# A change to a kernel

A Trainium2 kernel in raw Bass for eight cores. Each change is traced through the code before it is run; then its result is given, and at the end why.

## The inputs

From the reference program:

~~~python
kernel_name = 'mk_seq_postln_d1_jaxref_2048_a02b2d'
def setup_inputs(seed: int = 0):
    np.random.seed(seed)
    _w = jnp.asarray
    def _L0_attn_setup():
        import jax, jax.numpy as jnp
        import numpy as np
        B, S, D, H = (4, 2048, 2048, 16)
        DH = D // H
        key = jax.random.key(seed)
        ks = jax.random.split(key, 11)
        p = 0.02
        return {'x': jax.random.normal(ks[0], (B, S, D), jnp.float32), 'Wq': jax.random.normal(ks[1], (D, D), jnp.float32) * p, 'bq': jax.random.normal(ks[2], (D,), jnp.float32) * p, 'Wk': jax.random.normal(ks[3], (D, D), jnp.float32) * p, 'bk': jax.random.normal(ks[4], (D,), jnp.float32) * p, 'Wv': jax.random.normal(ks[5], (D, D), jnp.float32) * p, 'bv': jax.random.normal(ks[6], (D,), jnp.float32) * p, 'Wo': jax.random.normal(ks[7], (D, D), jnp.float32) * p, 'bo': jax.random.normal(ks[8], (D,), jnp.float32) * p, 'spiral_weight': jax.random.normal(ks[9], (H,), jnp.float32), 'helix_rotation': jax.random.normal(ks[10], (D,), jnp.float32)}
    _L0_attn_in = _L0_attn_setup()
    def _L0_ffn_setup():
        import jax, jax.numpy as jnp
        import numpy as np
        L, N, E, H, K = (2048, 8, 2048, 8192, 8)
        key = jax.random.key(seed)
        ks = jax.random.split(key, 6)
        return {'x': jax.random.normal(ks[0], (L, N, E), dtype=jnp.float32), 'proj1': jax.random.normal(ks[1], (H, E), dtype=jnp.float32) * 0.02, 'proj1_bias': jax.random.normal(ks[2], (H,), dtype=jnp.float32) * 0.02, 'proj2': jax.random.normal(ks[3], (E, H), dtype=jnp.float32) * 0.02, 'proj2_bias': jax.random.normal(ks[4], (E,), dtype=jnp.float32) * 0.02, 'gate_w': jax.random.normal(ks[5], (E, K), dtype=jnp.float32)}
    _L0_ffn_in = _L0_ffn_setup()
    _d = {
        "L0_attn_x": _L0_attn_in["x"],
        "L0_attn_Wq": _L0_attn_in["Wq"],
        "L0_attn_bq": _L0_attn_in["bq"],
        "L0_attn_Wk": _L0_attn_in["Wk"],
        "L0_attn_bk": _L0_attn_in["bk"],
        "L0_attn_Wv": _L0_attn_in["Wv"],
        "L0_attn_bv": _L0_attn_in["bv"],
        "L0_attn_Wo": _L0_attn_in["Wo"],
        "L0_attn_bo": _L0_attn_in["bo"],
        "L0_attn_spiral_weight": _L0_attn_in["spiral_weight"],
        "L0_attn_helix_rotation": _L0_attn_in["helix_rotation"],
        "L0_ffn_proj1": _L0_ffn_in["proj1"],
        "L0_ffn_proj1_bias": _L0_ffn_in["proj1_bias"],
        "L0_ffn_proj2": _L0_ffn_in["proj2"],
        "L0_ffn_proj2_bias": _L0_ffn_in["proj2_bias"],
        "L0_ffn_gate_w": _L0_ffn_in["gate_w"],
    }
    _x0 = _d["L0_attn_x"]
    _d["L0_attn_x"] = jax.random.normal(jax.random.fold_in(jax.random.key(seed), 1), (4, 2048, 2048), dtype=_x0.dtype)
    del _x0
    return _d
~~~

## The kernel

This version passes the check below. Parts that the changes do not touch are left out, as marked.

~~~python
import contextlib
import math
import numpy as np
import ml_dtypes
import concourse.bass as bass
import concourse.mybir as mybir
from concourse.bass_utils import run_bass_kernel_spmd
F32 = mybir.dt.float32
BF16 = mybir.dt.bfloat16
AF = mybir.ActivationFunctionType
ALU = mybir.AluOpType
AX = mybir.AxisListType
BF = ml_dtypes.bfloat16
PI = math.pi
RSQRT_DH = 1.0 / math.sqrt(128.0)
EPS = 1e-5
NRING = 6
G_Q, G_K, G_V, G_P1, G_P2 = 0, 16, 32, 48, 112
def ring(g):
    return g % NRING
def ring_full(g):
    return 16 * (g // NRING + 1)
WO_DONE = [(1, 2, 3, 4)] * 2 + [(3, 4, 1, 2)] + [(1, 2, 3, 4)] * 5
def build():
    nc = bass.Bass("TRN2", target_bir_lowering=False)
    xt = nc.dram_tensor("xt", [2048, 2048], F32, kind="ExternalInput").ap()
    xn = nc.dram_tensor("xn", [1024, 2048], F32, kind="ExternalInput").ap()
    wqt = nc.dram_tensor("wqt", [16, 128, 2048], F32, kind="ExternalInput").ap()
    wkt = nc.dram_tensor("wkt", [16, 128, 2048], F32, kind="ExternalInput").ap()
    wvt = nc.dram_tensor("wvt", [16, 128, 2048], F32, kind="ExternalInput").ap()
    won = nc.dram_tensor("won", [16, 128, 2048], F32, kind="ExternalInput").ap()
    p1t = nc.dram_tensor("p1t", [64, 128, 2048], F32, kind="ExternalInput").ap()
    p2n = nc.dram_tensor("p2n", [4, 16, 128, 2048], F32, kind="ExternalInput").ap()
    bq2 = nc.dram_tensor("bq2", [128, 16], F32, kind="ExternalInput").ap()
    bk2 = nc.dram_tensor("bk2", [128, 16], F32, kind="ExternalInput").ap()
    bv2 = nc.dram_tensor("bv2", [128, 16], F32, kind="ExternalInput").ap()
    bor = nc.dram_tensor("bor", [1, 2048], F32, kind="ExternalInput").ap()
    b2r = nc.dram_tensor("b2r", [1, 2048], F32, kind="ExternalInput").ap()
    b1b = nc.dram_tensor("b1b", [128, 64], F32, kind="ExternalInput").ap()
    helix2 = nc.dram_tensor("helix2", [128, 16], F32, kind="ExternalInput").ap()
    spiralr = nc.dram_tensor("spiralr", [1, 16], F32, kind="ExternalInput").ap()
    ones_sq = nc.dram_tensor("ones_sq", [128, 128], BF16, kind="ExternalInput").ap()
    ident = nc.dram_tensor("ident", [128, 128], BF16, kind="ExternalInput").ap()
    ones1f = nc.dram_tensor("ones1f", [1, 128], F32, kind="ExternalInput").ap()
    k_scr = nc.dram_tensor("k_scr", [2048, 2048], BF16, kind="Internal").ap()
    v_scr = nc.dram_tensor("v_scr", [16, 2048, 128], BF16, kind="Internal").ap()
    x1_scr = nc.dram_tensor("x1_scr", [1024, 2048], F32, kind="Internal").ap()
    r2_scr = nc.dram_tensor("r2_scr", [1024, 512], F32, kind="Internal").ap()
    out = nc.dram_tensor("out", [1024, 2048], F32, kind="ExternalOutput").ap()
    with contextlib.ExitStack() as ctx:
        def sbuf(name, shape, dt, **kw):
            return ctx.enter_context(nc.sbuf_tensor(name, shape, dt, **kw))
        def sem(name):
            return ctx.enter_context(nc.semaphore(name))
        H = sbuf("H", [128, 65536], BF16, is_transpose_dest=True)
        X = sbuf("X", [128, 16384], BF16)
        wslab = [sbuf(f"wslab_{i}", [128, 2048], BF16) for i in range(NRING)]
        b2_bc = sbuf("b2_bc", [128, 2048], F32)
        bo_bc = sbuf("bo_bc", [128, 2048], F32)
        ident_sb = sbuf("ident_sb", [128, 128], BF16)
        ln_st = [sbuf(f"ln_st{i}", [128, 24], F32) for i in range(8)]
        ln_mv = [sbuf(f"ln_mv{i}", [128, 2], F32) for i in range(8)]
        ln_sd = [sbuf(f"ln_sd{i}", [128, 1], F32) for i in range(8)]
        ln_rs = [sbuf(f"ln_rs{i}", [128, 1], F32) for i in range(8)]
        ln_nm = [sbuf(f"ln_nm{i}", [128, 1], F32) for i in range(8)]
# ... lines 66 to 72 left out
        tmp_f = X[:, 10240:12288].bitcast(F32)
        wo_sb = ([H[:, 32768 + i * 2048:32768 + (i + 1) * 2048] for i in range(7)]
                 + [pool16[i] for i in range(9)])
        xb = [H[:, 18432 + i * 4096:18432 + (i + 1) * 4096].bitcast(F32)
              for i in range(2)]
        x1bf = [H[:, 26624 + i * 2048:26624 + (i + 1) * 2048] for i in range(2)]
        hid = [H[:, i * 1024:(i + 1) * 1024] for i in range(64)]
        x1ld = [bo_bc[:, i * 512:(i + 1) * 512] for i in range(4)]
        r2 = [[H[:, i * 1024:(i + 1) * 1024].bitcast(F32) for i in range(8)],
              [X[:, i * 1024:(i + 1) * 1024].bitcast(F32) for i in range(8)],
              [X[:, 8192 + i * 1024:9216 + i * 1024].bitcast(F32) for i in range(8)],
              [H[:, 8192 + i * 1024:9216 + i * 1024].bitcast(F32) for i in range(8)]]
# ... lines 85 to 104 left out
        ps = ctx.enter_context(nc.psum_tensor("ps", [128, 4096], F32))
        psA, psB2, psC = ps[:, 0:2048], ps[:, 2048:3072], ps[:, 3072:4096]
        bank = [ps[:, i * 512:(i + 1) * 512] for i in range(8)]
        denraw = stage2[0].bitcast(F32)
        avraw = stage2[1].bitcast(F32)
        s_bias = sem("s_bias")
        s_xt = [sem(f"s_xt{i}") for i in range(16)]
        s_w = [sem(f"s_w{i}") for i in range(NRING)]
        s_kst = [sem("s_kst0"), sem("s_kst1")]
        s_vst = [sem("s_vst0"), sem("s_vst1")]
        s_vt = [sem(f"s_vt{i}") for i in range(16)]
        s_kh = [sem("s_kh0"), sem("s_kh1")]
        s_wo = [sem(f"s_wo{i}") for i in range(16)]
        s_xb = [sem("s_xb0"), sem("s_xb1")]
        s_x1w = [sem("s_x1w0"), sem("s_x1w1")]
        s_x1r = [sem(f"s_x1r{i}") for i in range(4)]
        s_r2w = [sem(f"s_r2w{i}") for i in range(4)]
        s_r2r = sem("s_r2r")
        s_out = sem("s_out")
        pe_spiral, pe_q, pe_qn = sem("pe_spiral"), sem("pe_q"), sem("pe_qn")
        pe_k, pe_kn, pe_negb = sem("pe_k"), sem("pe_kn"), sem("pe_negb")
        pe_v, pe_sc, pe_av = sem("pe_v"), sem("pe_sc"), sem("pe_av")
        pe_wo, pe_wod, pe_tr = sem("pe_wo"), sem("pe_wod"), sem("pe_tr")
        pe_f1, pe_p2, pe_f2 = sem("pe_f1"), sem("pe_p2"), sem("pe_f2")
        a_trig, a_q, a_qsq = sem("a_trig"), sem("a_q"), sem("a_qsq")
        a_k, a_ksq, a_bnd = sem("a_k"), sem("a_ksq"), sem("a_bnd")
        a_negb, a_v, a_exp = sem("a_negb"), sem("a_v"), sem("a_exp")
        a_den, a_sd1, a_x1 = sem("a_den"), sem("a_sd1"), sem("a_x1")
        a_xt, a_gelu, a_sd2 = sem("a_xt"), sem("a_gelu"), sem("a_sd2")
        a_out = sem("a_out")
        d_trig, d_const, d_qn = sem("d_trig"), sem("d_const"), sem("d_qn")
        d_kn, d_bmax, d_bneg = sem("d_kn"), sem("d_bmax"), sem("d_bneg")
        d_av, d_norm, d_r1 = sem("d_av"), sem("d_norm"), sem("d_r1")
        d_mv1, d_nm1, d_x1bf = sem("d_mv1"), sem("d_nm1"), sem("d_x1bf")
        d_r2, d_mv2, d_nm2 = sem("d_r2"), sem("d_mv2"), sem("d_nm2")
        d_st2 = sem("d_st2")
        d_out = sem("d_out")
        g_bo, g_b2, g_out = sem("g_bo"), sem("g_b2"), sem("g_out")
        def pt_buf(h, tc):
            if h == 0:
                return [pt_sb[0], pt_sb[1], pool_a[14], pool_a[15]][tc % 4]
            return pt_sb[tc % 2]
        def half(i, n=1024):
            return slice(i * n, (i + 1) * n)
        block = ctx.enter_context(nc.Block())
        @block.sync
        def _(e):
            for dst, src in ((helix_sb, helix2), (bq2_sb, bq2), (bk2_sb, bk2),
                             (bv2_sb, bv2), (b1_sb, b1b), (spiralr_sb, spiralr),
                             (ones_sq_sb, ones_sq), (ones1f_sb, ones1f),
                             (ident_sb, ident)):
                e.dma_start(out=dst[:], in_=src[:]).then_inc(s_bias, 16)
            e.dma_start(out=b2_bc[:], in_=b2r.to_broadcast([128, 2048])).then_inc(s_bias, 16)
            e.dma_start(out=bo_bc[:], in_=bor.to_broadcast([128, 2048])).then_inc(s_bias, 16)
            for j in range(16):
                e.wait_ge(a_k, 2 * j + 2)
# ... lines 161 to 182 left out
                    e.wait_ge(s_kst[0], 128)
                e.dma_start(out=stage[nh % 2][:],
                            in_=k_scr[nh * 128:(nh + 1) * 128, :]).then_inc(s_kh[nh % 2], 16)
            e.wait_ge(pe_av, 256)
            for s in range(2):
                e.dma_start(out=xb[s], in_=xn[s * 128:(s + 1) * 128, :]).then_inc(s_xb[s], 16)
            for s in range(8):
                e.wait_ge(g_b2, s + 1)
                e.dma_start(out=x1_scr[s * 128:(s + 1) * 128, :],
                            in_=xb[s % 2]).then_inc(s_x1w[s % 2], 16)
                if s + 2 < 8:
                    e.wait_ge(s_x1w[s % 2], 16 * (s // 2 + 1))
                    e.dma_start(out=xb[s % 2],
                                in_=xn[(s + 2) * 128:(s + 3) * 128, :]).then_inc(s_xb[s % 2], 16)
            e.wait_ge(s_x1w[0], 64)
            e.wait_ge(s_x1w[1], 64)
            e.wait_ge(g_bo, 8)
            def x1_load(n):
                p, s = divmod(n, 8)
                e.dma_start(out=x1ld[n % 4],
                            in_=x1_scr[s * 128:(s + 1) * 128, half(p, 512)],
                            ).then_inc(s_x1r[n % 4], 16)
            for n in range(4):
                x1_load(n)
            for n in range(8):
                e.wait_ge(d_r2, n + 1)
                e.dma_start(out=r2_scr[n * 128:(n + 1) * 128, :],
                            in_=x1ld[n % 4]).then_inc(s_r2w[n % 4], 16)
                e.wait_ge(s_r2w[n % 4], 16 * (n // 4 + 1))
                e.wait_ge(d_st2, n + 1)
                x1_load(n + 4)
            for n in range(12, 32):
                e.wait_ge(d_r2, n - 3)
                x1_load(n)
                if n == 28:
                    e.wait_ge(pe_p2, 50)
                    for s in range(8):
                        e.dma_start(out=r2[0][s], in_=r2_scr[s * 128:(s + 1) * 128, :],
                                    ).then_inc(s_r2r, 16)
            for s in range(8):
                rows = slice(s * 128, (s + 1) * 128)
                e.wait_ge(a_out, 2 * s + 1)
                e.dma_start(out=out[rows, 0:512], in_=r2[0][s]).then_inc(s_out, 16)
                e.wait_ge(d_out, s + 1)
                e.dma_start(out=out[rows, 1536:2048], in_=r2[3][s]).then_inc(s_out, 16)
                e.wait_ge(a_out, 2 * s + 2)
                e.dma_start(out=out[rows, 512:1024], in_=r2[1][s]).then_inc(s_out, 16)
                e.wait_ge(g_out, s + 1)
                e.dma_start(out=out[rows, 1024:1536], in_=r2[2][s]).then_inc(s_out, 16)
            e.wait_ge(s_out, 512)
        @block.gpsimd
        def _(e):
            def slab(g, src):
                e.dma_start(out=wslab[ring(g)][:], in_=src,
                            max_dma_last_dim=8192).then_inc(s_w[ring(g)], 16)
            for i in range(16):
                e.dma_start(out=pool16[i][:], in_=xt[i * 128:(i + 1) * 128, :],
                            max_dma_last_dim=8192).then_inc(s_xt[i], 16)
            for j in range(16):
                if j >= 6:
                    e.wait_ge(pe_q, j - 5)
                slab(G_Q + j, wqt[j])
            for j in range(16):
                if j < 6:
                    e.wait_ge(pe_q, 11 + j)
                else:
                    e.wait_ge(pe_k, 2 * (j - 5))
                slab(G_K + j, wkt[j])
            for j in range(16):
                if j < 6:
                    e.wait_ge(pe_k, 2 * (11 + j))
                else:
                    e.wait_ge(pe_v, 2 * (j - 5))
                slab(G_V + j, wvt[j])
            for d in range(16):
                if d < 7:
                    e.wait_ge(pe_sc, 32 * (d + 1))
                else:
                    e.wait_ge(pe_av, 240 + d - 6)
                e.dma_start(out=wo_sb[d], in_=won[d], max_dma_last_dim=8192).then_inc(s_wo[d], 16)
            for n in range(6):
                e.wait_ge(pe_v, 2 * (11 + n))
                slab(G_P1 + n, p1t[n])
            for s in range(8):
                e.wait_ge(s_xb[s % 2], 16 * (s // 2 + 1))
                if s == 0:
                    e.wait_ge(s_bias, 176)
                e.tensor_add(xb[s % 2], xb[s % 2], bo_bc[:]).then_inc(g_bo, 1)
                if s > 0:
                    e.wait_ge(a_x1, s)
                    e.tensor_add(xb[(s - 1) % 2], xb[(s - 1) % 2], b2_bc[:]).then_inc(g_b2, 1)
            e.wait_ge(a_x1, 8)
            e.tensor_add(xb[1], xb[1], b2_bc[:]).then_inc(g_b2, 1)
            for n in range(6, 64):
                e.wait_ge(pe_f1, n - 5)
                slab(G_P1 + n, p1t[n])
            for n in range(64):
                if n < 6:
                    e.wait_ge(pe_f1, 59 + n)
                else:
                    e.wait_ge(pe_p2, n - 5)
                slab(G_P2 + n, p2n[n // 16][n % 16])
            for s in range(8):
                e.wait_ge(d_nm2, s + 1)
                e.tensor_scalar(r2[2][s], r2[2][s], ln_rs[s][:], ln_nm[s][:],
                                ALU.mult, ALU.add).then_inc(g_out, 1)
        @block.tensor
        def _(t):
            t.wait_ge(s_bias, 176)
            t.matmul(psC[:, 0:16], ones1f_sb[:], spiralr_sb[:], start=True,
                     stop=True).then_inc(pe_spiral, 1)
            def q_norm(j):
                t.wait_ge(a_qsq, j + 1)
                if j > 0:
                    t.wait_ge(d_qn, j)
                t.matmul(psC[0:1, 0:512], ones_sq_sb[:, 0:1], pt_sb[0][:, 0:512],
                         start=True, stop=True)
                t.matmul(psC[0:1, 512:1024], ones_sq_sb[:, 0:1],
                         pt_sb[0][:, 512:1024], start=True,
                         stop=True).then_inc(pe_qn, 1)
            def k_norm(n):
                t.wait_ge(a_ksq, n + 1)
                if n > 0:
                    t.wait_ge(d_kn, n)
                else:
                    t.wait_ge(d_qn, 16)
                o = (n % 2) * 1024
                t.matmul(psC[0:1, 0:512], ones_sq_sb[:, 0:1],
                         stage2[0][:, o:o + 512], start=True, stop=True)
                t.matmul(psC[0:1, 512:1024], ones_sq_sb[:, 0:1],
                         stage2[0][:, o + 512:o + 1024], start=True,
                         stop=True).then_inc(pe_kn, 1)
            def proj_tile(w, rq, x0, done, first=False):
                for i in range(16):
                    if first:
                        t.wait_ge(s_xt[i], 16)
                    for sc in range(2):
                        ins = t.matmul(
                            psA[:, rq * 1024 + sc * 512:rq * 1024 + (sc + 1) * 512],
                            w[:, i * 128:(i + 1) * 128],
                            pool16[i][:, x0 + sc * 512:x0 + (sc + 1) * 512],
                            start=(i == 0), stop=(i == 15))
                ins.then_inc(done, 1)
            for j in range(16):
                t.wait_ge(s_w[ring(G_Q + j)], ring_full(G_Q + j))
                if j >= 2:
                    t.wait_ge(a_q, j - 1)
# ... lines 330 to 335 left out
            for n in range(32):
                j, hf = divmod(n, 2)
                if hf == 0:
                    t.wait_ge(s_w[ring(G_K + j)], ring_full(G_K + j))
                if n < 2:
                    t.wait_ge(a_q, 15 + n)
# ... lines 342 to 350 left out
            for n in range(32):
                j, hf = divmod(n, 2)
                if hf == 0:
                    t.wait_ge(s_w[ring(G_V + j)], ring_full(G_V + j))
                if n < 2:
                    t.wait_ge(a_k, 31 + n)
                else:
                    t.wait_ge(a_v, n - 1)
                proj_tile(wslab[ring(G_V + j)], hf, hf * 1024, pe_v)
            def den_av(h, tc):
                pt = pt_buf(h, tc)
                t.wait_ge(a_exp, h * 16 + tc + 1)
                if h == 0:
                    t.wait_ge(s_vt[tc], 16)
                    if tc == 0:
                        t.wait_ge(a_negb, 1)
                elif tc == 0:
                    t.wait_ge(a_den, h)
                    t.wait_ge(d_av, h)
                for sc in range(2):
                    t.matmul(psC[:, half(sc, 512)], ones_sq_sb[:],
                             pt[:, half(sc, 512)], start=(tc == 0), stop=(tc == 15))
                for sc in range(2):
                    ins = t.matmul(psB2[:, half(sc, 512)],
                                   pool16[tc][:, h * 128:(h + 1) * 128],
                                   pt[:, half(sc, 512)],
                                   start=(tc == 0), stop=(tc == 15))
                ins.then_inc(pe_av, 1)
# ... lines 379 to 394 left out
                    if tc > 0:
                        den_av(h, tc - 1)
                den_av(h, 15)
            def transposes(s):
                t.wait_ge(d_x1bf, s + 1)
                b0 = (s % 2) * 4
                for k in range(2):
                    dst = bank[b0 + k].bitcast(BF16)
                    for i in range(8):
                        c = (k * 8 + i) * 128
                        ins = t.transpose(dst[:, i * 128:(i + 1) * 128],
                                          x1bf[s % 2][:, c:c + 128], ident_sb[:])
                    ins.then_inc(pe_tr, 1)
            for d in range(16):
# ... lines 409 to 423 left out
            for s in range(2, 8):
                for c in ((2, 3, 0, 1) if s == 2 else range(4)):
                    b = (s % 2) * 4 + c
                    t.wait_ge(d_r1, 4 * (s - 2) + c + 1)
                    if c == 0:
                        if s == 2:
                            transposes(0)
                        t.wait_ge(a_xt, 2 * (s - 1))
                    for d in range(16):
                        ins = t.matmul(bank[b], pool_a[d][:, half(s, 128)],
                                       wo_sb[d][:, half(c, 512)],
                                       start=(d == 0), stop=(d == 15))
                    ins.then_inc(pe_wo, 1)
                    if c == 1 and s > 2:
                        transposes(s - 1)
                    if c == 1 and s == 2:
                        transposes(1)
            def f1(ho, c, b):
                g = G_P1 + ho
                for i in range(16):
                    ins = t.matmul(bank[b], wslab[ring(g)][:, half(i, 128)],
                                   X[:, i * 1024 + c * 512:i * 1024 + (c + 1) * 512],
                                   start=(i == 0), stop=(i == 15))
                return ins
            t.wait_ge(s_w[ring(G_P1)], ring_full(G_P1))
            t.wait_ge(a_xt, 14)
            f1(0, 0, 0)
            t.wait_ge(s_w[ring(G_P1 + 1)], ring_full(G_P1 + 1))
            f1(1, 0, 2)
            t.wait_ge(d_r1, 32)
            transposes(7)
            t.wait_ge(a_xt, 16)
            f1(0, 1, 1).then_inc(pe_f1, 1)
            f1(1, 1, 3).then_inc(pe_f1, 1)
            for ho in range(2, 64):
                g = G_P1 + ho
                b0 = 2 * (ho % 4)
                t.wait_ge(s_w[ring(g)], ring_full(g))
                if ho >= 4:
                    t.wait_ge(a_gelu, ho - 3)
                for i in range(16):
                    for c in range(2):
                        ins = t.matmul(bank[b0 + c], wslab[ring(g)][:, half(i, 128)],
                                       X[:, i * 1024 + c * 512:i * 1024 + (c + 1) * 512],
                                       start=(i == 0), stop=(i == 15))
                ins.then_inc(pe_f1, 1)
            for p in range(4):
                groups = ([[2 * i, 2 * i + 1] for i in range(8)] if p < 3 else
                          [[2 * i, 2 * i + 1] for i in range(6)] + [[12, 13, 14, 15]])
                for slabs in groups:
                    for s in range(8):
                        if slabs[0] == 0:
                            if p == 0:
                                if s % 2 == 0:
                                    t.wait_ge(a_gelu, 61 + s // 2)
                            else:
                                t.wait_ge(d_r2, 8 * (p - 1) + s + 1)
                        for sl in slabs:
                            g = G_P2 + p * 16 + sl
                            if s == 0:
                                t.wait_ge(s_w[ring(g)], ring_full(g))
                            for i in range(4):
                                k = sl * 4 + i
                                ins = t.matmul(bank[s], hid[k][:, half(s, 128)],
                                               wslab[ring(g)][:, half(i, 512)],
                                               start=(k == 0), stop=(k == 63))
                            if s == 7:
                                ins.then_inc(pe_p2, 1)
                            elif sl == 15:
                                ins.then_inc(pe_f2, 1)
        @block.scalar
        def _(a):
            a.wait_ge(d_trig, 1)
            a.activation(out=sinv[:], in_=w_sb[:], func=AF.Sin)
            a.drain()
            a.activation(out=cosv[:], in_=cw_sb[:], func=AF.Sin).then_inc(a_trig, 1)
            a.wait_ge(d_const, 1)
            for j in range(16):
# ... lines 502 to 508 left out
                a.activation(out=pt_sb[0][:], in_=pool_q[j][:],
                             func=AF.Square).then_inc(a_qsq, 1)
            for n in range(32):
                j, hf = divmod(n, 2)
# ... lines 513 to 521 left out
                a.activation(out=stage2[0][:, half(hf)], in_=stage[j % 2][:, half(hf)],
                             func=AF.Square).then_inc(a_ksq, 1)
            a.wait_ge(d_bmax, 1)
            a.activation(out=qkn[0:1, 113:114], in_=qkn[0:1, 112:113],
                         func=AF.Sqrt).then_inc(a_bnd, 1)
            a.wait_ge(pe_negb, 1)
            a.activation(out=negB[:], in_=psC[:, 0:1], func=AF.Copy).then_inc(a_negb, 1)
            for n in range(32):
                j, hf = divmod(n, 2)
# ... lines 531 to 536 left out
                a.activation(out=stage[j % 2][:, half(hf)], in_=psA[:, half(hf)],
                             func=AF.Identity, bias=bv2_sb[:, j:j + 1]).then_inc(a_v, 1)
            a.wait_ge(s_vst[0], 128)
            a.wait_ge(s_vst[1], 128)
# ... lines 541 to 543 left out
            for h in range(16):
                for tc in range(16):
# ... lines 546 to 552 left out
                    a.activation(out=pt_buf(h, tc)[:], in_=psA[:, half(tc % 2)],
                                 func=AF.Exp, bias=negB[:]).then_inc(a_exp, 1)
                a.wait_ge(pe_av, 16 * h + 16)
                if h > 0:
                    a.wait_ge(d_norm, h)
                a.activation(out=denraw[:, 0:1024], in_=psC[:],
                             func=AF.Copy).then_inc(a_den, 1)
            def xt_copy(s):
                for k in range(2):
                    a.wait_ge(pe_tr, 2 * s + k + 1)
                    a.activation(
                        out=X[:, k * 8192:(k + 1) * 8192].rearrange(
                            "p (i c) -> p i c", c=1024)[:, :, half(s, 128)],
                        in_=bank[(s % 2) * 4 + k].bitcast(BF16).rearrange(
                            "p (i c) -> p i c", c=128),
                        func=AF.Copy).then_inc(a_xt, 1)
            for s in range(8):
                if s > 2:
                    xt_copy(s - 1)
                a.wait_ge(d_mv1, s + 1)
                a.activation(out=ln_sd[s][:], in_=ln_mv[s][:, 1:2], func=AF.Sqrt,
                             bias=eps_sb[:]).then_inc(a_sd1, 1)
                a.wait_ge(d_x1bf, s + 1)
                if s == 7:
                    xt_copy(7)
                a.activation(out=xb[s % 2], in_=xb[s % 2], func=AF.Identity,
                             scale=ln_rs[s][:], bias=ln_nm[s][:]).then_inc(a_x1, 1)
                if s == 1:
                    xt_copy(0)
                    xt_copy(1)
            for ho in range(64):
                a.wait_ge(pe_f1, ho + 1)
                if ho == 18:
                    a.wait_ge(s_x1w[0], 64)
                    a.wait_ge(s_x1w[1], 64)
                a.activation(out=hid[ho], in_=ps[:, half(ho % 4)], func=AF.Gelu,
                             bias=b1_sb[:, ho:ho + 1]).then_inc(a_gelu, 1)
            for s in range(8):
                a.wait_ge(d_mv2, s + 1)
                a.activation(out=ln_sd[s][:], in_=ln_mv[s][:, 1:2], func=AF.Sqrt,
                             bias=eps_sb[:]).then_inc(a_sd2, 1)
                a.wait_ge(d_nm2, s + 1)
                for c in range(2):
                    a.activation(out=r2[c][s], in_=r2[c][s], func=AF.Identity,
                                 scale=ln_rs[s][:], bias=ln_nm[s][:]).then_inc(a_out, 1)
        @block.vector
        def _(v):
            v.wait_ge(s_bias, 176)
            v.memset(eps_sb[:], EPS)
            v.wait_ge(pe_spiral, 1)
# ... lines 603 to 647 left out
            for h in range(16):
# ... lines 649 to 652 left out
                v.reciprocal(tmp_f[:], denraw[:, 0:1024])
                v.drain()
                v.tensor_mul(pool_a[h][:], avraw[:, 0:1024],
                             tmp_f[:]).then_inc(d_norm, 1)
                v.drain()
            for s in range(8):
                v.wait_ge(g_bo, s + 1)
                for c in range(4):
                    v.wait_ge(pe_wo, 4 * s + WO_DONE[s][c])
                    v.tensor_add(xb[s % 2][:, half(c, 512)], bank[(s % 2) * 4 + c],
                                 xb[s % 2][:, half(c, 512)]).then_inc(d_r1, 1)
                    v.drain()
                    v.bn_stats(ln_st[s][:, c * 6:(c + 1) * 6], xb[s % 2][:, half(c, 512)])
                v.drain()
                v.bn_aggr(ln_mv[s][:], ln_st[s][:]).then_inc(d_mv1, 1)
                v.wait_ge(a_sd1, s + 1)
                v.reciprocal(ln_rs[s][:], ln_sd[s][:])
                v.drain()
                v.scalar_tensor_tensor(ln_nm[s][:], ln_mv[s][:, 0:1], -1.0, ln_rs[s][:],
                                       ALU.mult, ALU.mult)
                v.drain()
                if s >= 2:
                    v.wait_ge(pe_tr, 2 * (s - 1))
                v.tensor_scalar(x1bf[s % 2], xb[s % 2], ln_rs[s][:], ln_nm[s][:],
                                ALU.mult, ALU.add).then_inc(d_x1bf, 1)
            for p in range(4):
                for s in range(8):
                    n = p * 8 + s
                    if s < 7:
                        v.wait_ge(pe_f2, 7 * p + s + 1)
                    else:
                        v.wait_ge(pe_p2, 16 * p + 16)
                    v.wait_ge(s_x1r[n % 4], 16 * (n // 4 + 1))
                    v.tensor_add(x1ld[n % 4] if p == 0 else r2[p][s], bank[s],
                                 x1ld[n % 4]).then_inc(d_r2, 1)
                    v.drain()
                    v.bn_stats(ln_st[s][:, p * 6:(p + 1) * 6],
                               x1ld[n % 4] if p == 0 else r2[p][s]).then_inc(d_st2, 1)
                    if p == 3:
                        if s == 0:
                            v.wait_ge(s_r2r, 128)
                        v.drain()
                        v.bn_aggr(ln_mv[s][:], ln_st[s][:]).then_inc(d_mv2, 1)
                        v.wait_ge(a_sd2, s + 1)
                        v.reciprocal(ln_rs[s][:], ln_sd[s][:])
# ... lines 698 to 702 left out
                        v.tensor_scalar(r2[3][s], r2[3][s], ln_rs[s][:], ln_nm[s][:],
                                        ALU.mult, ALU.add).then_inc(d_out, 1)
    return nc
def stage_inputs(L0_attn_x, L0_attn_Wq, L0_attn_bq, L0_attn_Wk, L0_attn_bk,
# ... lines 707 to 712 left out
    def slabs(W, oc, ec):
        A = np.asarray(W, f).T
        return np.ascontiguousarray(
            A.reshape(ec, 128, oc, 128).transpose(2, 1, 0, 3)
        ).reshape(oc, 128, ec * 128)
# ... lines 718 to 743 left out
        b, half = divmod(c, 2)
# ... lines 745 to 752 left out
    return in_maps
def kernel(**inputs):
    in_maps = stage_inputs(**inputs)
    nc = build()
    res = run_bass_kernel_spmd(nc, in_maps, core_ids=list(range(8)))
    out = np.empty((4, 2048, 2048), np.float32)
    for c in range(8):
        b, half = divmod(c, 2)
        out[b, half * 1024:(half + 1) * 1024, :] = res.results[c]["out"]
    return out
~~~

## The check

Each version is built for the chip and then run in the instruction-level simulator with its race detector on. The run must end, and the outputs must be finite and agree with the reference within bounds. A version can fail by a data race, a semaphore race, a deadlock, NaN or inf, wrong values, a read of memory that it has not written, or a refusal by the build. The simulator fills memory that was never written with NaN and refuses most reads of bytes that still belong to an earlier tile.

## Change 1, to the kernel above

~~~diff
--- before.py
+++ after.py
@@ -21,6 +21,7 @@
 def ring_full(g):
     return 16 * (g // NRING + 1)
 WO_DONE = [(1, 2, 3, 4)] * 2 + [(3, 4, 1, 2)] + [(1, 2, 3, 4)] * 5
+TR_BANK = [4, 6, 0, 4, 0, 4, 0, 4]
 def build():
     nc = bass.Bass("TRN2", target_bir_lowering=False)
     xt = nc.dram_tensor("xt", [2048, 2048], F32, kind="ExternalInput").ap()
@@ -44,6 +45,7 @@
     ones1f = nc.dram_tensor("ones1f", [1, 128], F32, kind="ExternalInput").ap()
     k_scr = nc.dram_tensor("k_scr", [2048, 2048], BF16, kind="Internal").ap()
     v_scr = nc.dram_tensor("v_scr", [16, 2048, 128], BF16, kind="Internal").ap()
+    xbo_scr = nc.dram_tensor("xbo_scr", [1024, 2048], F32, kind="Internal").ap()
     x1_scr = nc.dram_tensor("x1_scr", [1024, 2048], F32, kind="Internal").ap()
     r2_scr = nc.dram_tensor("r2_scr", [1024, 512], F32, kind="Internal").ap()
     out = nc.dram_tensor("out", [1024, 2048], F32, kind="ExternalOutput").ap()
@@ -73,11 +75,13 @@
         tmp_f = X[:, 10240:12288].bitcast(F32)
         wo_sb = ([H[:, 32768 + i * 2048:32768 + (i + 1) * 2048] for i in range(7)]
                  + [pool16[i] for i in range(9)])
-        xb = [H[:, 18432 + i * 4096:18432 + (i + 1) * 4096].bitcast(F32)
-              for i in range(2)]
+        xb = [H[:, 18432:22528].bitcast(F32), H[:, 22528:26624].bitcast(F32), bo_bc[:]]
+        xbo = X[:, 12288:16384].bitcast(F32)
         x1bf = [H[:, 26624 + i * 2048:26624 + (i + 1) * 2048] for i in range(2)]
         hid = [H[:, i * 1024:(i + 1) * 1024] for i in range(64)]
         x1ld = [bo_bc[:, i * 512:(i + 1) * 512] for i in range(4)]
+        r2a = [X[:, 8192 + i * 1024:9216 + i * 1024].bitcast(F32) for i in range(8)]
+        p2_late = [H[:, 16384 + i * 2048:16384 + (i + 1) * 2048] for i in range(4)]
         r2 = [[H[:, i * 1024:(i + 1) * 1024].bitcast(F32) for i in range(8)],
               [X[:, i * 1024:(i + 1) * 1024].bitcast(F32) for i in range(8)],
               [X[:, 8192 + i * 1024:9216 + i * 1024].bitcast(F32) for i in range(8)],
@@ -115,10 +119,11 @@
         s_vt = [sem(f"s_vt{i}") for i in range(16)]
         s_kh = [sem("s_kh0"), sem("s_kh1")]
         s_wo = [sem(f"s_wo{i}") for i in range(16)]
-        s_xb = [sem("s_xb0"), sem("s_xb1")]
-        s_x1w = [sem("s_x1w0"), sem("s_x1w1")]
+        s_xn, s_xbo = sem("s_xn"), sem("s_xbo")
+        s_xb = [sem(f"s_xb{i}") for i in range(3)]
+        s_x1w = [sem(f"s_x1w{i}") for i in range(3)]
         s_x1r = [sem(f"s_x1r{i}") for i in range(4)]
-        s_r2w = [sem(f"s_r2w{i}") for i in range(4)]
+        s_r2w = sem("s_r2w")
         s_r2r = sem("s_r2r")
         s_out = sem("s_out")
         pe_spiral, pe_q, pe_qn = sem("pe_spiral"), sem("pe_q"), sem("pe_qn")
@@ -137,9 +142,8 @@
         d_av, d_norm, d_r1 = sem("d_av"), sem("d_norm"), sem("d_r1")
         d_mv1, d_nm1, d_x1bf = sem("d_mv1"), sem("d_nm1"), sem("d_x1bf")
         d_r2, d_mv2, d_nm2 = sem("d_r2"), sem("d_mv2"), sem("d_nm2")
-        d_st2 = sem("d_st2")
         d_out = sem("d_out")
-        g_bo, g_b2, g_out = sem("g_bo"), sem("g_b2"), sem("g_out")
+        g_bo, g_out = sem("g_bo"), sem("g_out")
         def pt_buf(h, tc):
             if h == 0:
                 return [pt_sb[0], pt_sb[1], pool_a[14], pool_a[15]][tc % 4]
@@ -183,20 +187,24 @@
                     e.wait_ge(s_kst[0], 128)
                 e.dma_start(out=stage[nh % 2][:],
                             in_=k_scr[nh * 128:(nh + 1) * 128, :]).then_inc(s_kh[nh % 2], 16)
+            e.wait_ge(s_xbo, 128)
+            e.wait_ge(g_bo, 8)
+            e.dma_start(out=xb[2], in_=xbo_scr[256:384, :]).then_inc(s_xb[2], 16)
             e.wait_ge(pe_av, 256)
             for s in range(2):
-                e.dma_start(out=xb[s], in_=xn[s * 128:(s + 1) * 128, :]).then_inc(s_xb[s], 16)
+                e.dma_start(out=xb[s], in_=xbo_scr[s * 128:(s + 1) * 128, :]).then_inc(s_xb[s], 16)
             for s in range(8):
-                e.wait_ge(g_b2, s + 1)
+                e.wait_ge(a_x1, s + 1)
                 e.dma_start(out=x1_scr[s * 128:(s + 1) * 128, :],
-                            in_=xb[s % 2]).then_inc(s_x1w[s % 2], 16)
-                if s + 2 < 8:
-                    e.wait_ge(s_x1w[s % 2], 16 * (s // 2 + 1))
-                    e.dma_start(out=xb[s % 2],
-                                in_=xn[(s + 2) * 128:(s + 3) * 128, :]).then_inc(s_xb[s % 2], 16)
-            e.wait_ge(s_x1w[0], 64)
-            e.wait_ge(s_x1w[1], 64)
-            e.wait_ge(g_bo, 8)
+                            in_=xb[s % 3]).then_inc(s_x1w[s % 3], 16)
+                if s + 3 < 8:
+                    e.wait_ge(s_x1w[s % 3], 16 * (s // 3 + 1))
+                    e.dma_start(out=xb[s % 3],
+                                in_=xbo_scr[(s + 3) * 128:(s + 4) * 128, :],
+                                ).then_inc(s_xb[s % 3], 16)
+            e.wait_ge(s_x1w[0], 48)
+            e.wait_ge(s_x1w[1], 48)
+            e.wait_ge(s_x1w[2], 32)
             def x1_load(n):
                 p, s = divmod(n, 8)
                 e.dma_start(out=x1ld[n % 4],
@@ -204,31 +212,30 @@
                             ).then_inc(s_x1r[n % 4], 16)
             for n in range(4):
                 x1_load(n)
-            for n in range(8):
+            for n in range(24):
                 e.wait_ge(d_r2, n + 1)
-                e.dma_start(out=r2_scr[n * 128:(n + 1) * 128, :],
-                            in_=x1ld[n % 4]).then_inc(s_r2w[n % 4], 16)
-                e.wait_ge(s_r2w[n % 4], 16 * (n // 4 + 1))
-                e.wait_ge(d_st2, n + 1)
                 x1_load(n + 4)
-            for n in range(12, 32):
-                e.wait_ge(d_r2, n - 3)
-                x1_load(n)
-                if n == 28:
-                    e.wait_ge(pe_p2, 50)
-                    for s in range(8):
-                        e.dma_start(out=r2[0][s], in_=r2_scr[s * 128:(s + 1) * 128, :],
-                                    ).then_inc(s_r2r, 16)
+                if n < 8:
+                    e.dma_start(out=r2_scr[n * 128:(n + 1) * 128, :],
+                                in_=r2a[n]).then_inc(s_r2w, 16)
+            e.wait_ge(s_r2w, 128)
+            e.wait_ge(pe_p2, 50)
+            for s in range(8):
+                e.dma_start(out=r2[0][s], in_=r2_scr[s * 128:(s + 1) * 128, :],
+                            ).then_inc(s_r2r, 16)
             for s in range(8):
                 rows = slice(s * 128, (s + 1) * 128)
+                if s < 4:
+                    e.wait_ge(d_r2, 25 + s)
+                    x1_load(28 + s)
+                e.wait_ge(d_out, s + 1)
+                e.dma_start(out=out[rows, 1536:2048], in_=r2[3][s]).then_inc(s_out, 16)
                 e.wait_ge(a_out, 2 * s + 1)
                 e.dma_start(out=out[rows, 0:512], in_=r2[0][s]).then_inc(s_out, 16)
-                e.wait_ge(d_out, s + 1)
-                e.dma_start(out=out[rows, 1536:2048], in_=r2[3][s]).then_inc(s_out, 16)
+                e.wait_ge(g_out, s + 1)
+                e.dma_start(out=out[rows, 1024:1536], in_=r2[2][s]).then_inc(s_out, 16)
                 e.wait_ge(a_out, 2 * s + 2)
                 e.dma_start(out=out[rows, 512:1024], in_=r2[1][s]).then_inc(s_out, 16)
-                e.wait_ge(g_out, s + 1)
-                e.dma_start(out=out[rows, 1024:1536], in_=r2[2][s]).then_inc(s_out, 16)
             e.wait_ge(s_out, 512)
         @block.gpsimd
         def _(e):
@@ -248,6 +255,17 @@
                 else:
                     e.wait_ge(pe_k, 2 * (j - 5))
                 slab(G_K + j, wkt[j])
+                if j < 8:
+                    rows = slice(j * 128, (j + 1) * 128)
+                    if j == 0:
+                        e.wait_ge(s_bias, 176)
+                    else:
+                        e.wait_ge(s_xbo, 16 * j)
+                    e.dma_start(out=xbo, in_=xn[rows, :]).then_inc(s_xn, 16)
+                    e.wait_ge(s_xn, 16 * (j + 1))
+                    e.tensor_add(xbo, xbo, bo_bc[:]).then_inc(g_bo, 1)
+                    e.wait_ge(g_bo, j + 1)
+                    e.dma_start(out=xbo_scr[rows, :], in_=xbo).then_inc(s_xbo, 16)
             for j in range(16):
                 if j < 6:
                     e.wait_ge(pe_k, 2 * (11 + j))
@@ -263,25 +281,19 @@
             for n in range(6):
                 e.wait_ge(pe_v, 2 * (11 + n))
                 slab(G_P1 + n, p1t[n])
-            for s in range(8):
-                e.wait_ge(s_xb[s % 2], 16 * (s // 2 + 1))
-                if s == 0:
-                    e.wait_ge(s_bias, 176)
-                e.tensor_add(xb[s % 2], xb[s % 2], bo_bc[:]).then_inc(g_bo, 1)
-                if s > 0:
-                    e.wait_ge(a_x1, s)
-                    e.tensor_add(xb[(s - 1) % 2], xb[(s - 1) % 2], b2_bc[:]).then_inc(g_b2, 1)
-            e.wait_ge(a_x1, 8)
-            e.tensor_add(xb[1], xb[1], b2_bc[:]).then_inc(g_b2, 1)
             for n in range(6, 64):
                 e.wait_ge(pe_f1, n - 5)
                 slab(G_P1 + n, p1t[n])
-            for n in range(64):
+            for n in range(60):
                 if n < 6:
                     e.wait_ge(pe_f1, 59 + n)
                 else:
                     e.wait_ge(pe_p2, n - 5)
                 slab(G_P2 + n, p2n[n // 16][n % 16])
+            e.wait_ge(pe_p2, 54)
+            for i in range(4):
+                e.dma_start(out=p2_late[i], in_=p2n[3][12 + i],
+                            max_dma_last_dim=8192).then_inc(s_w[ring(G_P2 + 60 + i)], 16)
             for s in range(8):
                 e.wait_ge(d_nm2, s + 1)
                 e.tensor_scalar(r2[2][s], r2[2][s], ln_rs[s][:], ln_nm[s][:],
@@ -395,9 +407,8 @@
                     if tc > 0:
                         den_av(h, tc - 1)
                 den_av(h, 15)
-            def transposes(s):
+            def transposes(s, b0):
                 t.wait_ge(d_x1bf, s + 1)
-                b0 = (s % 2) * 4
                 for k in range(2):
                     dst = bank[b0 + k].bitcast(BF16)
                     for i in range(8):
@@ -425,19 +436,23 @@
                 for c in ((2, 3, 0, 1) if s == 2 else range(4)):
                     b = (s % 2) * 4 + c
                     t.wait_ge(d_r1, 4 * (s - 2) + c + 1)
-                    if c == 0:
-                        if s == 2:
-                            transposes(0)
+                    if s == 2 and c == 1:
+                        t.wait_ge(d_r1, 6)
+                        transposes(0, 4)
+                    if s == 3 and c % 2 == 0:
+                        t.wait_ge(a_xt, 2 + c)
+                    if s > 3 and c == 0:
                         t.wait_ge(a_xt, 2 * (s - 1))
                     for d in range(16):
                         ins = t.matmul(bank[b], pool_a[d][:, half(s, 128)],
                                        wo_sb[d][:, half(c, 512)],
                                        start=(d == 0), stop=(d == 15))
                     ins.then_inc(pe_wo, 1)
-                    if c == 1 and s > 2:
-                        transposes(s - 1)
-                    if c == 1 and s == 2:
-                        transposes(1)
+                    if s == 2 and c == 1:
+                        t.wait_ge(d_r1, 8)
+                        transposes(1, 6)
+                    if s > 2 and c == 1:
+                        transposes(s - 1, TR_BANK[s - 1])
             def f1(ho, c, b):
                 g = G_P1 + ho
                 for i in range(16):
@@ -451,7 +466,7 @@
             t.wait_ge(s_w[ring(G_P1 + 1)], ring_full(G_P1 + 1))
             f1(1, 0, 2)
             t.wait_ge(d_r1, 32)
-            transposes(7)
+            transposes(7, TR_BANK[7])
             t.wait_ge(a_xt, 16)
             f1(0, 1, 1).then_inc(pe_f1, 1)
             f1(1, 1, 3).then_inc(pe_f1, 1)
@@ -469,7 +484,7 @@
                 ins.then_inc(pe_f1, 1)
             for p in range(4):
                 groups = ([[2 * i, 2 * i + 1] for i in range(8)] if p < 3 else
-                          [[2 * i, 2 * i + 1] for i in range(6)] + [[12, 13, 14, 15]])
+                          [[2 * i, 2 * i + 1] for i in range(4)] + [list(range(8, 16))])
                 for slabs in groups:
                     for s in range(8):
                         if slabs[0] == 0:
@@ -482,10 +497,11 @@
                             g = G_P2 + p * 16 + sl
                             if s == 0:
                                 t.wait_ge(s_w[ring(g)], ring_full(g))
+                            w = p2_late[sl - 12] if p == 3 and sl >= 12 else wslab[ring(g)]
                             for i in range(4):
                                 k = sl * 4 + i
                                 ins = t.matmul(bank[s], hid[k][:, half(s, 128)],
-                                               wslab[ring(g)][:, half(i, 512)],
+                                               w[:, half(i, 512)],
                                                start=(k == 0), stop=(k == 63))
                             if s == 7:
                                 ins.then_inc(pe_p2, 1)
@@ -563,7 +579,7 @@
                     a.activation(
                         out=X[:, k * 8192:(k + 1) * 8192].rearrange(
                             "p (i c) -> p i c", c=1024)[:, :, half(s, 128)],
-                        in_=bank[(s % 2) * 4 + k].bitcast(BF16).rearrange(
+                        in_=bank[TR_BANK[s] + k].bitcast(BF16).rearrange(
                             "p (i c) -> p i c", c=128),
                         func=AF.Copy).then_inc(a_xt, 1)
             for s in range(8):
@@ -575,7 +591,7 @@
                 a.wait_ge(d_x1bf, s + 1)
                 if s == 7:
                     xt_copy(7)
-                a.activation(out=xb[s % 2], in_=xb[s % 2], func=AF.Identity,
+                a.activation(out=xb[s % 3], in_=xb[s % 3], func=AF.Identity,
                              scale=ln_rs[s][:], bias=ln_nm[s][:]).then_inc(a_x1, 1)
                 if s == 1:
                     xt_copy(0)
@@ -583,8 +599,8 @@
             for ho in range(64):
                 a.wait_ge(pe_f1, ho + 1)
                 if ho == 18:
-                    a.wait_ge(s_x1w[0], 64)
-                    a.wait_ge(s_x1w[1], 64)
+                    a.wait_ge(s_x1w[0], 48)
+                    a.wait_ge(s_x1w[1], 48)
                 a.activation(out=hid[ho], in_=ps[:, half(ho % 4)], func=AF.Gelu,
                              bias=b1_sb[:, ho:ho + 1]).then_inc(a_gelu, 1)
             for s in range(8):
@@ -656,13 +672,13 @@
                              tmp_f[:]).then_inc(d_norm, 1)
                 v.drain()
             for s in range(8):
-                v.wait_ge(g_bo, s + 1)
+                v.wait_ge(s_xb[s % 3], 16 * (s // 3 + 1))
                 for c in range(4):
                     v.wait_ge(pe_wo, 4 * s + WO_DONE[s][c])
-                    v.tensor_add(xb[s % 2][:, half(c, 512)], bank[(s % 2) * 4 + c],
-                                 xb[s % 2][:, half(c, 512)]).then_inc(d_r1, 1)
+                    v.tensor_add(xb[s % 3][:, half(c, 512)], bank[(s % 2) * 4 + c],
+                                 xb[s % 3][:, half(c, 512)]).then_inc(d_r1, 1)
                     v.drain()
-                    v.bn_stats(ln_st[s][:, c * 6:(c + 1) * 6], xb[s % 2][:, half(c, 512)])
+                    v.bn_stats(ln_st[s][:, c * 6:(c + 1) * 6], xb[s % 3][:, half(c, 512)])
                 v.drain()
                 v.bn_aggr(ln_mv[s][:], ln_st[s][:]).then_inc(d_mv1, 1)
                 v.wait_ge(a_sd1, s + 1)
@@ -673,21 +689,28 @@
                 v.drain()
                 if s >= 2:
                     v.wait_ge(pe_tr, 2 * (s - 1))
-                v.tensor_scalar(x1bf[s % 2], xb[s % 2], ln_rs[s][:], ln_nm[s][:],
+                v.tensor_scalar(x1bf[s % 2], xb[s % 3], ln_rs[s][:], ln_nm[s][:],
                                 ALU.mult, ALU.add).then_inc(d_x1bf, 1)
+            def add_b2(n):
+                v.wait_ge(s_x1r[n % 4], 16 * (n // 4 + 1))
+                v.tensor_add(x1ld[n % 4], x1ld[n % 4], b2_bc[:, half(n // 8, 512)])
             for p in range(4):
+                acc = r2a if p == 0 else r2[p]
                 for s in range(8):
                     n = p * 8 + s
+                    if s % 4 == 0:
+                        for k in range(4):
+                            add_b2(n + k)
+                        v.drain()
                     if s < 7:
                         v.wait_ge(pe_f2, 7 * p + s + 1)
                     else:
                         v.wait_ge(pe_p2, 16 * p + 16)
-                    v.wait_ge(s_x1r[n % 4], 16 * (n // 4 + 1))
-                    v.tensor_add(x1ld[n % 4] if p == 0 else r2[p][s], bank[s],
-                                 x1ld[n % 4]).then_inc(d_r2, 1)
+                    if p == 2 and s == 0:
+                        v.wait_ge(s_r2w, 128)
+                    v.tensor_add(acc[s], bank[s], x1ld[n % 4]).then_inc(d_r2, 1)
                     v.drain()
-                    v.bn_stats(ln_st[s][:, p * 6:(p + 1) * 6],
-                               x1ld[n % 4] if p == 0 else r2[p][s]).then_inc(d_st2, 1)
+                    v.bn_stats(ln_st[s][:, p * 6:(p + 1) * 6], acc[s])
                     if p == 3:
                         if s == 0:
                             v.wait_ge(s_r2r, 128)
~~~

### Trace

1. The diff in order:
- `TR_BANK` and DRAM `xbo_scr` are added.
- `xb` gets a third slot, `bo_bc`. `xbo` is X 12288:16384, `r2a` is X 8192:16384, and `p2_late` is H 16384:24576.
- Semaphores: `s_xn` and `s_xbo` are new, `s_xb` and `s_x1w` become three, `s_r2w` becomes one, and `d_st2` and `g_b2` go.
- Sync: xb loads come from `xbo_scr`, x1 stores follow `a_x1`, and the r2 and output loops are reordered.
- GpSimd: x+bo is computed in the K loop, the slab loop stops at 60, and four late loads follow.
- PE: transposes move by `TR_BANK`, the waits for s=2 and 3 change, and the last group is 8..15.
- ACT: bank and slot indices change, and so do the `ho == 18` waits.
- DVE: `s_xb` waits, `add_b2`, and `acc`.

2. `xbo`, j=0: wait `s_bias` 176, load, wait `s_xn` 16, add, wait `g_bo` 1, store. At j=1, `s_xbo` 16 precedes the reload; at j=7, 112. One increment is outstanding per wait. Any other users of X 12288:16384 in the K phase would be in left-out lines; the printed `tmp_f` ends at 12288.

3. Does loading `xb[2]` overwrite `bo_bc` while GpSimd reads it? Sync waits `s_xbo` 128 and `g_bo` 8, so all eight adds are finished. `xbo_scr` is fully written before any read.

4. xb rotation. Slot 0 takes s=0,3,6, slot 1 takes 1,4,7, slot 2 takes 2,5. Reload s+3 waits `s_x1w[s%3]` at `16*(s//3+1)`, for example s=4: slot 1, value 32. The final values 48, 48, 32 match 3, 3, 2 stores. The store waits `a_x1`, ACT's in-place write follows `d_x1bf`, and DVE waits `s_xb`, for s=5 slot 2 at 32. At `ho == 18` only slots 0 and 1 lie in H, so two waits are enough there. `x1_load` into `bo_bc` follows `s_x1w[2]` 32.

5. Transpose banks.
- s=2, c=1: `d_r1` 6 says banks 4,5 of s=1 were read; `transposes(0, 4)` goes there. After the c=1 matmul, `d_r1` 8 frees 6,7 for `transposes(1, 6)`.
- s=3: c=0 waits `a_xt` 2 (banks 4,5 copied) and c=2 waits 4 (banks 6,7). After c=1, `transposes(2, 0)` waits `d_x1bf` 3, which follows DVE's reads of banks 0..3.
- s=4 waits `a_xt` 6, covering banks 0,1; s=7 waits 12, covering `transposes(5, 4)`.
- At the end `transposes(7, 4)` uses 4,5 and f1 uses 0..3; f1 for ho=2 at banks 4,5 follows `a_xt` 16.

Could ACT and PE block each other? After s=1 ACT waits `pe_tr` 4, which needs `d_x1bf` 2, whose `a_sd1` 2 ACT has already issued. That closes it. DVE rewrites x1bf[0] at s=2 after `pe_tr` 2.

6. P2 accumulators. For p=0 DVE writes `r2a`, X 8192:16384, after `pe_f2`, so all f1 reads of X are past. The store to `r2_scr` follows `d_r2`; p=2 reuses those bytes after `s_r2w` 128, the total of eight stores. `add_b2` waits `s_x1r` per slot, and a drain separates it from the reader. Slot n%4 is reloaded after `d_r2` n+1, when its reader is done; `bn_stats` now reads `acc`, so the loss of `d_st2` costs nothing.

7. Tail liveness. Loads 28..31 are issued at s=0..3 of the output loop, after `d_out`, `a_out` and `g_out` for earlier s. DVE needs them only at p=3, s=4, and produces `d_out` 1..4 before that. `s_r2r` needs `pe_p2` 50, which PE reaches once it has `d_r2` 24 and slabs 48 and 49; sync has passed its own wait for `d_r2` 24 before. r2[0] overwrites hid 0..7, last used by slabs 0,1 of p=3: 48+2=50.

8. `p2_late` bytes: H 16384:24576 is hid 16..23, which is slabs 4,5. `pe_p2` 54 is incremented by the s=7 matmul of sl=5 in p=3, and matmuls complete in order, so the reads are over. PE waits `s_w` at s=0 for sl 12..15 before using the tiles. The loads for sl 8..11 (n=56..59) wait `pe_p2` 51..54, all reached before the group 8..15, so there is no cycle.

9. `s_w` counts of the late loads. g = 112+60+i = 172..175, rings 4, 5, 0, 1. `ring_full(172)` is 16*29 = 464. The previous user of ring 4 is g=166 (n=54, p=3 sl 6), awaited at 16*28 = 448.

Is the wait for 448 behind PE when g=172 is issued? Before, n=60 waited `pe_p2` 55, incremented by a matmul of sl 6 at s=7, after PE's wait on 448. Now `e.wait_ge(pe_p2, 54)` comes from sl 5, and the next PE step is `t.wait_ge(s_w[4], 448)` for sl 6 at s=0. Nothing orders that wait before the increments of g=172.

10. The other rings. g=173 increments `s_w[5]` while PE may still have to wait 448 for g=167 (sl 7). g=174 increments `s_w[0]`, with g=168 (sl 8) awaited at 464; g=175 does the same to `s_w[1]` with g=169 (sl 9). GpSimd issues n=56..59 just before on `pe_p2` 51..54, so these loads can be in flight together with the late ones.

Does one queue order them? The Trainium skill's DMA page says it does not: two DMAs in flight on one semaphore can together reach the count before the first has landed, because engines finish independently. For g=168 and g=174, `s_w[0]` could go from 448 to 464 with increments of both, and PE would read `wslab[0]` with part of slab 168 missing.

11. Can a later line close this? The late DMAs have no wait besides `pe_p2` 54, which n=59 already waited for. PE's wait on sl 8 comes a whole group after 54. The destinations differ (`p2_late`, not `wslab`), so the bytes are protected, but the counter is not. The gap stands on every schedule as a missing order, even if the data usually arrive in time.

12. Weighing: banks, slots, accumulators and liveness close. The shared `s_w` counters do not: waits for slabs 54..57 can be met by increments of slabs 60..63. The forecast is a semaphore race, with a data race on `wslab` as its possible consequence. If the detector accepts same-queue DMAs as ordered, the version would pass.

Verdict before the run: it fails with a semaphore race (chance of passing: 17 in 100).

### Result

The version failed with a semaphore race.

~~~text
SemaphoreRace: Pool (I-789) increments semaphore 121:s_w4 from 448 to 464 and is not ordered after PE (I-10520)'s wait for it >= 448, which can be met by Pool (I-777) (incremented it to 448) and also by this update: on hardware the wait may pass after either.
~~~

## Trying a fix

Step 9 found this fault: I-789 is the late load g=172, I-777 the load g=166, and I-10520 PE's wait for 448 on `s_w[4]`. Step 10 names the same slip on rings 5, 0 and 1. Each late load needs a counter of its own.

~~~diff
--- before.py
+++ after.py
@@ -121,4 +121,5 @@
         s_wo = [sem(f"s_wo{i}") for i in range(16)]
         s_xn, s_xbo = sem("s_xn"), sem("s_xbo")
+        s_late = [sem(f"s_late{i}") for i in range(4)]
         s_xb = [sem(f"s_xb{i}") for i in range(3)]
         s_x1w = [sem(f"s_x1w{i}") for i in range(3)]
@@ -294,5 +295,5 @@
             for i in range(4):
                 e.dma_start(out=p2_late[i], in_=p2n[3][12 + i],
-                            max_dma_last_dim=8192).then_inc(s_w[ring(G_P2 + 60 + i)], 16)
+                            max_dma_last_dim=8192).then_inc(s_late[i], 16)
             for s in range(8):
                 e.wait_ge(d_nm2, s + 1)
@@ -496,7 +497,10 @@
                         for sl in slabs:
                             g = G_P2 + p * 16 + sl
-                            if s == 0:
+                            late = p == 3 and sl >= 12
+                            if s == 0 and late:
+                                t.wait_ge(s_late[sl - 12], 16)
+                            elif s == 0:
                                 t.wait_ge(s_w[ring(g)], ring_full(g))
-                            w = p2_late[sl - 12] if p == 3 and sl >= 12 else wslab[ring(g)]
+                            w = p2_late[sl - 12] if late else wslab[ring(g)]
                             for i in range(4):
                                 k = sl * 4 + i
~~~

Each `s_late` counter has one load and one PE wait for 16, so no other increment can meet it. The last increments of `s_w` are now those of n=54..59, each issued after PE passed the wait on the previous slab of its ring. Four more semaphores stay within 256: numbers near 230 are expected from `s_w4` being 121. The remaining risk is a fault late in the kernel, or a clash of `xbo` with left-out users of X. Chance of passing: 88 in 100.

The patched version passed the check.

The pass confirms that private counters cure the fault, with no wait added and the overlap of the late loads kept. It also shows no clash of `xbo` with other users of X in the simulator; the patched version was not run on a chip. The counters for rings 5, 0 and 1 were not tested alone. "Each late load needs a counter of its own" is too strong: one separate counter, awaited at 64, would also keep them off `s_w`.

## Why change 1 failed

The deciding rule is in the message and in the Trainium skill's DMA page: two DMAs in flight on one semaphore can fill the count before the first has landed. A chip could therefore run slab 6 on a partly loaded `wslab[4]` (not run).

Before the change slab 60 waited `pe_p2` 55, raised by slab 6's matmul at s = 7, behind PE's wait for slab 6's own load.

The trace in hindsight. The forecast was right, and by the true cause. Step 9 decided it, with `pe_p2` 54 coming from slab 5. Steps 10 and 11 rightly extend it to rings 5, 0 and 1, though the message names only ring 4. The result settles the doubt left in step 12: the detector does not take issue order on Pool's queue as order for this wait. The `wslab` data race named there has the same cause. Step 2 left any other K-phase users of `xbo`'s bytes to left-out lines; the patched version keeps `xbo` unchanged and passes.

To carry over. When loads leave a ring for new buffers but keep the ring's semaphores, recheck that each load is still ordered after the consumer's wait for the previous count on that semaphore, or else after the increments which that wait counts; here slab 60's gate fell from `pe_p2` 55 to 54.
